# A change to a kernel

A Trainium2 kernel in raw Bass. Each change is traced through the code before it is run; then its result is given, and at the end why.

## The inputs

From the reference program:

~~~python
kernel_name = 'mk_early_fusion_d1_tok_img1024_r4_722d51'
~~~

The reference program's inputs, by name, type and shape:

~~~text
x: float32 [8, 256, 64, 2]
txt: float32 [8, 128, 256]
L0_tok_log_dt: float32 [256]
L0_tok_inv_A_real: float32 [256, 64]
L0_tok_A_imag: float32 [256, 64]
L0_tok_B_ri: float32 [256, 64, 2]
L0_attn_W_ret: float32 [256, 256]
L0_attn_b_ret: float32 [256]
L0_attn_ln1_scale: float32 [256]
L0_attn_ln1_bias: float32 [256]
L0_attn_W1: float32 [256, 1024]
L0_attn_b1: float32 [1024]
L0_attn_W2: float32 [1024, 256]
L0_attn_b2: float32 [256]
L0_attn_ln2_scale: float32 [256]
L0_attn_ln2_bias: float32 [256]
L0_ffn_gate_w: float32 [8, 256]
L0_ffn_we_gate: float32 [8, 256, 256]
L0_ffn_we_up: float32 [8, 256, 256]
L0_ffn_we_down: float32 [8, 256, 256]
L0_ffn_ws_gate: float32 [512, 256]
L0_ffn_ws_up: float32 [512, 256]
L0_ffn_ws_down: float32 [256, 512]
~~~

## The kernel

This version passes the check below. Parts that the changes do not touch are left out, as marked.

~~~python
from contextlib import ExitStack
import math
import concourse.bass as bass
from concourse import mybir
ALU = mybir.AluOpType
ACT = mybir.ActivationFunctionType
AX = mybir.AxisListType
F32 = mybir.dt.float32
FR = mybir.dt.float32r
BF16 = mybir.dt.bfloat16
I32 = mybir.dt.int32
U32 = mybir.dt.uint32
P = 128
B, S_SSM, N_STATE = 8, 256, 64
S_TXT, D = 128, 256
SEQ = S_SSM + S_TXT
TB = SEQ // P
NT = B * TB
DC = D // P
NA, NB = 4, 64
HP = S_SSM // 2
HC = 16
NCHUNK = HP // HC
POOL_CHUNKS = 2
CA = B * NA
F_ATT = 1024
FB = F_ATT // P
NE = 8
EPS = 1e-5
RSQRT_SEED = float(0xdf3759df)
TOK = B * SEQ
TOPK = 2
CAP = math.ceil(1.25 * TOK * TOPK / NE)
HALF = CAP // 2
XP = 120
XT = HALF // XP
I_EXP, I_SH = 256, 512
EB, SB = I_EXP // P, I_SH // P
OUT_OF_RANGE = 1 << 17
UNITS = 2 * NE
# ... lines 41 to 47 stand in the diff
def ssm_phase(nc, io, scratch, per, xs):
    with ExitStack() as ctx:
        sb = lambda name, shape, dt=F32: ctx.enter_context(nc.sbuf_tensor(name, shape, dt))
        sem = lambda name: ctx.enter_context(nc.semaphore(name))
        dt_bc = sb("dt_bc", [P, HP])
        inv_a = sb("inv_a", [P, HP])
        a_im = sb("a_im", [P, HP])
        b_re = sb("b_re", [P, HP])
        b_im = sb("b_im", [P, HP])
        c_in = sb("c_in", [P, 2, HP, B])
        u = sb("u", [P, HP])
        v = sb("v", [P, HP])
        s1 = sb("s1", [P, HP])
        s2 = sb("s2", [P, HP])
        s3 = sb("s3", [P, HP])
        s4 = sb("s4", [P, HP])
        pw_re = sb("pw_re", [P, HP, NB + 1])
        pw_im = sb("pw_im", [P, HP, NB + 1])
        w_re = sb("w_re", [P, HP, NA])
        w_im = sb("w_im", [P, HP, NA])
        g_re = sb("g_re", [P, HP, B])
        g_im = sb("g_im", [P, HP, B])
        gn_re = sb("gn_re", [P, HP, B])
        gn_im = sb("gn_im", [P, HP, B])
        l_re = sb("l_re", [P, HP, B, NA])
        l_im = sb("l_im", [P, HP, B, NA])
        tv = [sb(f"tv{j}", [P, HP * 8]) for j in range(4)]
        tp = [sb(f"tp{j}", [P, HC * 32]) for j in range(4)]
        k_out = sb("k_out", [P, 2, 2, HC * NB // 4])
        psK = ctx.enter_context(nc.psum_tensor("psK", [P, 2, 4, 512], F32))
        ident, raw = per["ident"], per["raw"]
        zero = sb("zero", [P, NE * CAP * D // P // ZERO_PARTS])
        raw_loaded, zero_made, zeroed = sem("raw_loaded"), sem("zero_made"), sem("zeroed")
        ident_made = sem("ident_made")
        loads = [sem(f"ssm_load{j}") for j in range(6)]
        exps = sem("exps")
        base = sem("base")
        dve_c = sem("dve_chain")
        pool_c = sem("pool_chain")
# ... lines 87 to 107 left out
        def tables(eng, link, wait, tmp, k):
# ... lines 109 to 120 left out
            t4 = [x[:, 0:HC * 32].rearrange("p (h c a) -> p h c a", h=HC, c=B) for x in tmp]
            gb = lambda g: g[:, h, :].unsqueeze(3).to_broadcast([P, HC, B, NA])
            wb = lambda w: w[:, h, :].unsqueeze(2).to_broadcast([P, HC, B, NA])
            link(eng.tensor_tensor(t4[0], gb(g_re), wb(w_re), ALU.mult))
            link(eng.tensor_tensor(t4[1], gb(g_im), wb(w_im), ALU.mult))
            link(eng.tensor_tensor(t4[2], gb(gn_re), wb(w_im), ALU.mult))
            link(eng.tensor_tensor(t4[3], gb(gn_im), wb(w_re), ALU.mult))
            wait()
            eng.tensor_tensor(l_re[:, h], t4[0], t4[1], ALU.subtract).then_inc(tab[k], 1)
            link(eng.tensor_tensor(l_im[:, h], t4[2], t4[3], ALU.add))
            wait()
        @block.sync
        def _(sp):
# ... lines 134 to 142 left out
            xs_flat = xs.rearrange("(p r) d -> p (r d)", p=P)
# ... lines 144 to 157 left out
        def _(act):
# ... lines 159 to 162 left out
            for k in range(NCHUNK):
                for half in range(2):
# ... lines 165 to 167 left out
                    nc.scalar.activation(k_out[:, k % 2, half, :], psK[:, half, k % 4, 0:HC * NB // 4], ACT.Copy).then_inc(evac, 1)
        @block.vector
        def _(dve):
# ... lines 171 to 213 left out
            dve.sem_inc(base, 1)
            for k in range(NCHUNK - POOL_CHUNKS):
                tables(V, link, wait, tv, k)
                dve.sem_inc(tab[k], 1)
        @block.gpsimd
        def _(pool):
# ... lines 220 to 231 left out
            for k in range(NCHUNK - POOL_CHUNKS, NCHUNK):
                tables(nc.gpsimd, link, wait, tp, k)
                pool.sem_inc(tab[k], 1)
# ... lines 235 to 250 left out
def ln_stats(V, dve, sem, seen, tiles, st, mv, rstd, nmr, fillers=()):
    n = len(tiles)
    fillers = list(fillers)
    rstd, nmr = rstd[:, 0:n], nmr[:, 0:n]
    diff, total, sq, var, half = (mv[:, j, 0:n] for j in range(5))
    mean_e, sq_e, mean_o, sq_o = (st[:, 0:n, j] for j in (1, 2, 4, 5))
    for j, x in enumerate(tiles):
        V.bn_stats(st[:, j, :], x).then_inc(sem, 1)
    def after_last(k):
        if fillers:
            fillers.pop(0)()
        dve.wait_ge(sem, seen + k)
    after_last(n)
    V.tensor_tensor(diff, mean_e, mean_o, ALU.subtract).then_inc(sem, 1)
    V.tensor_tensor(total, mean_e, mean_o, ALU.add).then_inc(sem, 1)
    V.tensor_tensor(sq, sq_e, sq_o, ALU.add).then_inc(sem, 1)
    after_last(n + 3)
    V.scalar_tensor_tensor(out=diff, in0=diff, scalar=0.25, in1=diff, op0=ALU.mult, op1=ALU.mult).then_inc(sem, 1)
    V.tensor_scalar(sq, sq, 1.0 / D, EPS, ALU.mult, ALU.add).then_inc(sem, 1)
    k = n + 5
    after_last(k)
    V.tensor_tensor(var, sq, diff, ALU.add).then_inc(sem, 1)
    after_last(k + 1)
    V.tensor_scalar(half.bitcast(I32), var.bitcast(I32), 1, None, ALU.logical_shift_right).then_inc(sem, 1)
    after_last(k + 2)
    V.tensor_scalar(rstd.bitcast(U32), half.bitcast(I32), -1.0, RSQRT_SEED, ALU.mult, ALU.add).then_inc(sem, 1)
    k += 3
    for _ in range(3):
        after_last(k)
        V.scalar_tensor_tensor(out=half, in0=rstd, scalar=0.5, in1=rstd, op0=ALU.mult, op1=ALU.mult).then_inc(sem, 1)
        after_last(k + 1)
        V.tensor_tensor(half, half, var, ALU.mult).then_inc(sem, 1)
        after_last(k + 2)
        V.scalar_tensor_tensor(out=rstd, in0=half, scalar=1.5, in1=rstd, op0=ALU.subtract, op1=ALU.mult).then_inc(sem, 1)
        k += 3
    after_last(k)
    V.scalar_tensor_tensor(out=nmr, in0=total, scalar=-0.5, in1=rstd, op0=ALU.mult, op1=ALU.mult).then_inc(sem, 1)
    assert k + 1 == ln_signals(n) and not fillers
def ln_signals(n):
    return n + 18
FILL_B, LOWS_MID, SPLIT_T3, W1_T2 = 0, 4, 7, 4
ONE, TWO = ln_signals(TB), ln_signals(2 * TB)
def attn_phase(nc, io, scratch, per, xs):
    H, zT, ident, gate_w = per["H"], per["zT"], per["ident"], per["gate_w"]
    rz, nmz, rt, scat = per["rz"], per["nmz"], per["route"], per["scattered"]
    lg_rows, ring = rt["lg"], rt["ring"]
    with ExitStack() as ctx:
        sb = lambda name, shape, dt=F32: ctx.enter_context(nc.sbuf_tensor(name, shape, dt))
        sem = lambda name: ctx.enter_context(nc.semaphore(name))
# ... lines 300 to 309 left out
        halves = sb("halves", [P, SEQ])
        primer = sb("primer", [1, 1])
        xn = sb("xn", [P, TB, D])
        xT = sb("xT", [P, DC, SEQ])
        x_hi = sb("x_hi", [P, DC, SEQ], FR)
        x_lo = sb("x_lo", [P, DC, SEQ], FR)
        th = sb("th", [P, DC, SEQ])
        ret = sb("ret", [P, DC, SEQ])
        h1n = sb("h1n", [P, TB, D])
        h1T = [sb(f"h1T{q}", [P, DC, SEQ]) for q in range(2)]
        h1_hi = sb("h1_hi", [P, DC, SEQ], FR)
        h1_lo = sb("h1_lo", [P, DC, SEQ], FR)
        NG = 6
        g = [sb(f"g{j}", [P, SEQ]) for j in range(NG)]
        g_hi = sb("g_hi", [P, FB, SEQ], FR)
        g_lo = sb("g_lo", [P, FB, SEQ], FR)
        r2T = sb("r2T", [P, DC, SEQ])
        n2 = sb("n2", [P, TB, D])
        zn = sb("zn", [P, TB, D])
        lg_feat = sb("lg_feat", [NE, SEQ])
        st = [sb(f"st{j}", [P, 2 * TB, 6]) for j in range(2)]
        mv = [sb(f"mv{j}", [P, 5, 2 * TB]) for j in range(2)]
        rs = [sb(f"rs{j}", [P, 2 * TB]) for j in range(2)]
        nm = [sb(f"nm{j}", [P, 2 * TB]) for j in range(2)]
        pm = lambda name: ctx.enter_context(nc.psum_tensor(name, [P, 2, 512], F32))
        psX, psY, psF, psG = pm("psX"), pm("psY"), pm("psF"), pm("psG")
        rowsY = psY[:].rearrange("p a b -> p (a b)")
        tokY = [rowsY[:, D * t:D * (t + 1)] for t in range(TB)]
        X = psX[:, :, 0:SEQ]
        Y = psY[:, :, 0:SEQ]
        LG = psG[:, 0, 0:TB * NE].rearrange("p (t e) -> p t e", e=NE)
# ... lines 341 to 346 left out
        ln_a, ln_b, kept = sem("ln_a"), sem("ln_b"), sem("kept")
        x_ready, t1, x_copied, x_split = sem("x_ready"), sem("t1"), sem("x_copied"), sem("x_split")
        ret_mm, tanh_done, scan, r_ready = sem("ret_mm"), sem("tanh_done"), sem("scan"), sem("r_ready")
        t2, h1n_ready, t3, h1_copied = sem("t2"), sem("h1n_ready"), sem("t3"), sem("h1_copied")
        h1_hi_s, h1_lo_s = sem("h1_hi_s"), sem("h1_lo_s")
        w1_mm, gelu, g_hi_s, g_lo_s = sem("w1_mm"), sem("gelu"), sem("g_hi_s"), sem("g_lo_s")
        w2_mm, r2, t4, n2_ready = sem("w2_mm"), sem("r2"), sem("t4"), sem("n2_ready")
        n2_scaled, h_biased, h_new = sem("n2_scaled"), sem("h_biased"), sem("h_new")
        z_ready, t5, z_copied = sem("z_ready"), sem("t5"), sem("z_copied")
        made, route, r_exp, counted, prefix = sem("made"), sem("route"), sem("r_exp"), sem("counted"), sem("prefix")
        routed, z_rows = sem("routed_first"), sem("z_rows_first")
        lg_mm, lg_copied, lg_turned, lg_kept = sem("lg_mm"), sem("lg_copied"), sem("lg_turned"), sem("lg_kept")
        block = ctx.enter_context(nc.Block())
        V, A, G, T = nc.vector, nc.scalar, nc.gpsimd, nc.tensor
        Ht = lambda b, t: H[:, bass.ds(b * TB + t, 1), :].rearrange("p o d -> p (o d)")
        Hb = lambda b: H[:, bass.ds(b * TB, TB), :]
        slice_of = lambda x, b: x[:, bass.ds(b * TB, TB)]
# ... lines 364 to 370 left out
        def parts(i):
            if type(i) is not int:
                return (True,) * 5
            return tuple(0 <= i + d < B for d in (0, -1, -2, -3, 1))
        def signals_a(i):
            if type(i) is not int:
                return i * TWO + (2 * ONE - 2 * TWO)
            return sum(ln_signals(TB * (parts(j)[0] + parts(j)[2])) if parts(j)[0] or parts(j)[2] else 0
                       for j in range(i))
        def signals_b(i):
            if type(i) is not int:
                return i * TWO + (3 * ONE - 2 * TWO)
            return ONE + sum(ln_signals(TB * (parts(j)[4] + parts(j)[2])) if parts(j)[4] or parts(j)[2] else 0
                             for j in range(i))
        @block.sync
        def _(sp):
            sp.dma_start(ln2s[:], io["ln2_scale"].to_broadcast([P, D])).then_inc(consts[0], 16)
            for b in range(B):
                for t in range(S_SSM // P):
                    sp.dma_start(H[:, b * TB + t, :], scratch[t * P:(t + 1) * P, b, :]).then_inc(h_loaded, 16)
                sp.dma_start(H[:, b * TB + TB - 1, :], io["txt"][b]).then_inc(h_loaded, 16)
                sp.wait_ge(h_loaded, 16 * TB * (b + 1))
                if b == 0:
                    sp.dma_start(ln2b[:], io["ln2_bias"].to_broadcast([P, D])).then_inc(consts[1], 16)
            sp.wait_ge(w_split, 3)
            sp.wait_ge(half_b, 2)
            sp.wait_ge(w_pool, 2)
            sp.dma_start(raw[:, 0:W_SH], io["sh_w"]).then_inc(next_loaded, 16)
            sp.dma_start(raw[:, W_SH:W_SH + W_EX], io["ex_w"][0]).then_inc(next_loaded, 16)
            sp.wait_ge(next_loaded, 32)
        @block.gpsimd
        def _(pool):
            G.memset(halves[:], 0.5).then_inc(w_pool, 1)
            for e in range(NE):
                G.memset(rt["desc"][:, :, e:e + 1], float(NE - e)).then_inc(made, 1)
            G.memset(rt["ones"][:], 1.0).then_inc(made, 1)
            G.memset(rt["below"][:], 1.0).then_inc(made, 1)
            pool.wait_ge(made, NE + 2)
            G.affine_select(out=rt["below"][:], in_=rt["below"][:], compare_op=ALU.is_gt, fill=0.0, base=0,
                            pattern=[[1, P]], channel_multiplier=-1).then_inc(made, 1)
            pool.wait_ge(w_split, 3)
# ... lines 412 to 417 stand in the diff
                if front:
                    pool.wait_ge(x_ready, f + 1)
# ... lines 420 to 434 stand in the diff
            V.tensor_tensor(ret_w[1][:], ret_raw, ret_w[0][:].bitcast(F32), ALU.subtract).then_inc(half_b, 1)
            dve.wait_ge(w_split, 2)
            V.tensor_tensor(w1[1][:], w1_raw, w1[0][:].bitcast(F32), ALU.subtract).then_inc(half_b, 1)
            dve.wait_ge(consts[2], 16)
            V.tensor_scalar(cols[:, 4, :], cols[:, 0, :], 0.5, None, ALU.mult).then_inc(half_b, 1)
            def g_low(b, f):
                dve.wait_ge(gelu, b * (2 * FB) + (2 * f + 2))
                V.tensor_tensor(g_lo[:, f, :], g[f % NG][:], g_hi[:, f, :].bitcast(F32), ALU.subtract)\
                    .then_inc(g_lo_s, 1)
            def residual(b, q, k):
                dve.wait_ge(w2_mm, b * DC + k + 1)
                V.scalar_tensor_tensor(out=r2T[:, k, :], in0=psG[:, k, 0:SEQ], scalar=cols[:, 3, k:k + 1],
                                       in1=h1T[q][:, k, :], op0=ALU.add, op1=ALU.add).then_inc(r2, 1)
            links = [0]
            def link(ins):
                links[0] += 1
                ins.then_inc(route, 1)
                dve.wait_ge(route, links[0])
            scores, choose, place = router(V, dve, link, rt, 0, ROUTED_FIRST * TB, psX[:, 1, :], r_exp, counted, prefix)
            def x_low(b):
                dve.wait_ge(x_copied, (b + 1) * 2)
                V.tensor_tensor(x_lo[:], X, x_hi[:].bitcast(F32), ALU.subtract).then_inc(x_split, 1)
            def h1_low(b, q, k):
                dve.wait_ge(h1_copied, b * (2 * DC) + (2 * k + 2))
                V.tensor_tensor(h1_lo[:, k, :], h1T[q][:, k, :], h1_hi[:, k, :].bitcast(F32), ALU.subtract).then_inc(h1_lo_s, 1)
            def step(i, q):
                front, mid, tail, last, more = parts(i)
# ... lines 462 to 467 stand in the diff
                        dve.wait_ge(t4, t + 1)
                        tiles += tokY
# ... lines 470 to 476 stand in the diff
                        V.tensor_tensor_scan(ret[:, k, :], halves[:], th[:, k, :], -2.0, ALU.mult, ALU.add).then_inc(scan, 1)
                    dve.wait_ge(scan, (f + 1) * DC)
                    V.scalar_tensor_tensor(out=ret[:], in0=ret[:], scalar=0.25, in1=xT[:], op0=ALU.mult, op1=ALU.add)\
                        .then_inc(r_ready, 1)
                for low in take(LOWS_MID):
                    low()
# ... lines 483 to 495 stand in the diff
                    V.tensor_tensor(Hb(t), Hb(t), n2[:], ALU.add).then_inc(h_new, 1)
                if front or tail:
                    tiles = []
                    if front:
                        dve.wait_ge(t2, f + 1)
                        tiles += tokY
                    if tail:
                        tiles += [Ht(t, j) for j in range(TB)]
                        dve.wait_ge(w_pool, 1)
                        dve.wait_ge(h_new, t + 1)
                    ln_stats(V, dve, ln_a, signals_a(i), tiles, st[0], mv[0], rs[0], nm[0], take(len(lows)))
# ... lines 507 to 512 stand in the diff
                    residual(m, 1 - q, 0)
                if tail:
                    o = TB if front else 0
                    dve.wait_ge(ln_a, signals_a(i) + (TWO if front else ONE))
                    V.tensor_copy(slice_of(rz, t), rs[0][:, o:o + TB])
                    V.tensor_copy(slice_of(nmz, t), nm[0][:, o:o + TB]).then_inc(kept, 1)
                if front:
                    h1_low(f, q, 0)
                if mid:
                    residual(m, 1 - q, 1)
                if front:
                    h1_low(f, q, 1)
            dve.wait_ge(w_pool, 1)
            dve.wait_ge(h_loaded, 16 * TB)
            ln_stats(V, dve, ln_b, 0, [Ht(0, j) for j in range(TB)], st[1], mv[1], rs[1], nm[1])
            x_low(0)
            iterations(dve, step)
        @block.scalar
        def _(act):
            act.dma_start(cols[:, 0:4, :], io["cols"]).then_inc(consts[2], 16)
            act.dma_start(b1[:], io["b1"]).then_inc(consts[3], 16)
            act.dma_start(gate_w[:], io["gate_w"]).then_inc(consts[4], 16)
            A.activation(primer[:], ident[0:1, 0:1], ACT.Gelu_apprx_tanh)
            A.activation(ret_w[0][:], ret_raw, ACT.Copy).then_inc(w_split, 1)
            A.activation(w1[0][:], w1_raw, ACT.Copy).then_inc(w_split, 1)
            A.activation(w2[0][:], w2_raw, ACT.Copy).then_inc(w_split, 1)
            def normalise(out, src, group, j):
                return A.activation(out, src, ACT.Identity, bias=nm[group][:, j:j + 1], scale=rs[group][:, j:j + 1])
            def x_of(b, signals, o):
                act.wait_ge(ln_b, signals)
                if type(b) is not int or b >= 1:
                    act.wait_ge(t1, b)
                for j in range(TB):
                    a = normalise(xn[:, j, :], Ht(b, j), 1, o + j)
                a.then_inc(x_ready, 1)
            def gelu_of(b, f, first):
                act.wait_ge(w1_mm, b * FB + f + 1)
                if f >= NG or not first:
                    act.wait_ge(g_lo_s, b * FB + (f - NG + 1))
                for out in (g[f % NG][:], g_hi[:, f, :]):
                    A.activation(out, psF[:, f % 2, 0:SEQ], ACT.Gelu_apprx_tanh, bias=b1[:, f:f + 1]).then_inc(gelu, 1)
            def x_copies(b):
                act.wait_ge(t1, b + 1)
                A.activation(x_hi[:], X, ACT.Copy).then_inc(x_copied, 1)
                A.activation(xT[:], X, ACT.Copy, bias=0.5).then_inc(x_copied, 1)
            def h1_of(q, k):
                for out in (h1T[q][:, k, :], h1_hi[:, k, :]):
                    A.activation(out, X[:, k, :], ACT.Identity, bias=cols[:, 2, k:k + 1],
                                 scale=cols[:, 1, k:k + 1]).then_inc(h1_copied, 1)
            def step(i, q):
                front, mid, tail, last, more = parts(i)
                f, m, t = i, i - 1, i - 2
                first = type(i) is int and i == 1
                if front:
                    act.wait_ge(ret_mm, f + 1)
                    for k in range(DC):
                        A.activation(th[:, k, :], X[:, k, :], ACT.Tanh, bias=cols[:, 4, k:k + 1], scale=0.5)\
                            .then_inc(tanh_done, 1)
                if mid:
                    for k in range(3):
                        gelu_of(m, k, first)
                if tail:
                    act.wait_ge(ln_b, signals_b(i) + (TWO if more else ONE))
                    for j in range(TB):
                        a = normalise(n2[:, j, :], tokY[j], 1, j)
                    a.then_inc(n2_ready, 1)
                if mid:
                    gelu_of(m, 3, first)
                if more:
                    x_of(f + 1, signals_b(i) + (TWO if tail else ONE), TB if tail else 0)
                if mid:
                    for k in (4, 5):
                        gelu_of(m, k, first)
                if more:
                    x_copies(f + 1)
                if mid:
                    for k in (6, 7):
                        gelu_of(m, k, first)
                if type(i) is int and i == B:
                    z_staging()
                if front:
                    act.wait_ge(ln_a, signals_a(i) + (TWO if tail else ONE))
                    for j in range(TB):
                        a = normalise(h1n[:, j, :], tokY[j], 0, j)
                    a.then_inc(h1n_ready, 1)
                if tail:
                    if not front:
                        act.wait_ge(ln_a, signals_a(i) + ONE)
                    if type(i) is not int or i >= 3:
                        act.wait_ge(t5, t)
                    for j in range(TB):
                        a = normalise(zn[:, j, :], Ht(t, j), 0, (TB if front else 0) + j)
                    a.then_inc(z_ready, 1)
                if front:
                    act.wait_ge(t3, f + 1)
# ... lines 608 to 614 stand in the diff
                if front:
                    h1_of(q, 1)
                if type(i) is int and i == B - 1:
                    act.wait_ge(route, 2)
                    A.activation(rt["sc"][:, 0:ROUTED_FIRST * TB, :], lg_rows[:, 0:ROUTED_FIRST * TB, :], ACT.Exp).then_inc(r_exp, 1)
                    A.activation(primer[:], ident[0:1, 0:1], ACT.Gelu_apprx_tanh)
                if last:
                    act.wait_ge(lg_turned, t)
                    A.activation(lg_rows[:, bass.ds((t - 1) * TB, TB), :], LG, ACT.Copy).then_inc(lg_kept, 1)
            def z_staging():
                for b in range(ROUTED_FIRST):
                    act.wait_ge(kept, b + 1)
                    for j in range(TB):
                        n = b * TB + j
                        a = A.activation(z_staged(ring, b, j), H[:, n, :], ACT.Identity, bias=nmz[:, n:n + 1], scale=rz[:, n:n + 1])
                    a.then_inc(z_rows, 1)
            act.wait_ge(half_b, 3)
            for j in (3, 4):
                act.wait_ge(consts[j], 16)
            x_of(0, ONE, 0)
            x_copies(0)
            iterations(act, step)
        @block.tensor
        def _(pe):
            def to_features(src, ps):
                for t in range(TB):
                    for k in range(DC):
                        mm = T.transpose(ps[:, k, t * P:(t + 1) * P], src[:, t, k * P:(k + 1) * P], ident[:])
                return mm
            def to_tokens(src):
                for t in range(TB):
                    for k in range(DC):
                        mm = T.transpose(rowsY[:, t * D + k * P:t * D + (k + 1) * P], src[:, k, t * P:(t + 1) * P], ident[:])
                return mm
            def product(out, w, cols_, act_hi, act_lo, first, last):
                T.matmul(out, w[0][cols_], act_hi, start=first, stop=False)
                T.matmul(out, w[0][cols_], act_lo, start=False, stop=False)
                return T.matmul(out, w[1][cols_], act_hi, start=False, stop=last)
            def hidden(b, f, first):
                if f >= 2 or not first:
                    pe.wait_ge(gelu, b * (2 * FB) + (2 * f - 2))
                for k in range(DC):
                    mm = product(psF[:, f % 2, 0:SEQ], w1, (slice(None), k, slice(f * P, (f + 1) * P)),
                                 h1_hi[:, k, :], h1_lo[:, k, :], k == 0, k == DC - 1)
                mm.then_inc(w1_mm, 1)
            def down(b, n, ks):
                for k in ks:
                    if n == 0:
                        pe.wait_ge(g_lo_s, b * FB + k + 1)
                    mm = product(psG[:, n, 0:SEQ], w2, (slice(None), k, slice(n * P, (n + 1) * P)),
# ... lines 665 to 667 left out
            def step(i, q):
                front, mid, tail, last, more = parts(i)
                f, m, t = i, i - 1, i - 2
                first = type(i) is int and i == 1
                if front:
                    pe.wait_ge(x_split, f + 1)
                    if mid:
                        pe.wait_ge(h1_copied, f * (2 * DC))
                    for n in range(DC):
                        for k in range(DC):
                            mm = product(psX[:, n, 0:SEQ], ret_w, (slice(None), k, slice(n * P, (n + 1) * P)),
                                         x_hi[:, k, :], x_lo[:, k, :], k == 0, k == DC - 1)
                    mm.then_inc(ret_mm, 1)
                if mid:
                    pe.wait_ge(h1_lo_s, (m + 1) * DC)
                    for k in range(W1_T2):
                        hidden(m, k, first)
                if front:
                    pe.wait_ge(r_ready, f + 1)
                    if tail:
                        pe.wait_ge(n2_ready, t + 1)
                    to_tokens(ret).then_inc(t2, 1)
                if mid:
                    for k in range(W1_T2, 5):
                        hidden(m, k, first)
                if more:
                    pe.wait_ge(x_ready, f + 2)
                    if front:
                        pe.wait_ge(tanh_done, (f + 1) * DC)
                    to_features(xn, psX).then_inc(t1, 1)
                if mid:
                    if tail:
                        pe.wait_ge(r2, m * DC)
                    if parts(i - 1)[3]:
                        pe.wait_ge(lg_kept, t - 1)
                    hidden(m, 5, first)
                    down(m, 0, range(0, 3))
                    hidden(m, 6, first)
                    down(m, 0, range(3, 5))
                    hidden(m, 7, first)
                    down(m, 0, range(5, 8))
                    if type(i) is int and i == B:
                        pe.wait_ge(counted, 1)
                        places(T, psX[:, 1, :], rt, 0, ROUTED_FIRST * TB).then_inc(prefix, 1)
                    down(m, 1, range(0, SPLIT_T3))
                if front:
                    pe.wait_ge(h1n_ready, f + 1)
                    if more:
                        pe.wait_ge(x_split, f + 2)
                    to_features(h1n, psX).then_inc(t3, 1)
# ... lines 718 to 725 stand in the diff
                        pe.wait_ge(r2, m * DC + 1)
                    else:
                        pe.wait_ge(lg_kept, t - 1)
                    for k in range(DC):
                        mm = T.matmul(psG[0:NE, 0, 0:SEQ], gate_w[:, k, :], zT[:, k, bass.ds((t - 1) * SEQ, SEQ)],
                                      start=(k == 0), stop=(k == DC - 1))
                    mm.then_inc(lg_mm, 1)
                if last:
# ... lines 734 to 741 stand in the diff
                if last:
                    for j in range(TB):
                        mm = T.transpose(LG[:, j, :], lg_feat[:, j * P:(j + 1) * P], ident[0:NE, 0:NE])
                    mm.then_inc(lg_turned, 1)
            pe.wait_ge(half_b, 2)
            pe.wait_ge(consts[4], 16)
            pe.wait_ge(w_pool, 2)
            pe.wait_ge(x_ready, 1)
            to_features(xn, psX).then_inc(t1, 1)
            iterations(pe, step)
def route_buffers(sb):
    row = lambda name, dt=F32: sb(name, [P, NT, NE], dt)
    col = lambda name: sb(name, [P, NT])
    return dict(
        lg=row("lg"), sc=row("sc"), tmp=row("r_tmp"), oh=[row(f"oh{k}") for k in range(TOPK)], desc=row("desc"),
        cnt=row("cnt", BF16), below=sb("below", [P, P], BF16), ones=sb("ones", [P, P], BF16),
        mx=col("r_max"), sm=col("r_sum"), den=col("r_den"),
        top=[col(f"top{k}") for k in range(TOPK)], who=[col(f"who{k}") for k in range(TOPK)],
        pos=[col(f"pos{k}") for k in range(TOPK)], keep=[col(f"keep{k}") for k in range(TOPK)],
        wgt=[col(f"wgt{k}") for k in range(TOPK)],
        slot_in=sb("slot_in", [P, TOPK, NT], U32), slot_out=sb("slot_out", [P, TOPK, NT], U32),
        ring=[sb(f"ring{q}", [P, TB, TOPK, D]) for q in range(2)])
def router(V, dve, link, rt, t0, t1, ps, exp_done, counted, prefix):
    n = t1 - t0
    row = lambda name: rt[name][:, t0:t1, :]
    col = lambda x: x[:, t0:t1]
    bc = lambda x: col(x).unsqueeze(2).to_broadcast([P, n, NE])
    lg, sc, tmp = row("lg"), row("sc"), row("tmp")
    oh = [x[:, t0:t1, :] for x in rt["oh"]]
    sm, den = rt["sm"], rt["den"]
    top, who, pos, keep, wgt = (rt[x] for x in ("top", "who", "pos", "keep", "wgt"))
    def scores():
        link(V.tensor_reduce(col(rt["mx"]), lg, AX.X, ALU.max))
        link(V.tensor_tensor(lg, lg, bc(rt["mx"]), ALU.subtract))
    def choose():
        dve.wait_ge(exp_done, 1)
        link(V.tensor_reduce(col(sm), sc, AX.X, ALU.add))
        link(V.reciprocal(col(sm), col(sm)))
        link(V.tensor_tensor(sc, sc, bc(sm), ALU.mult))
        for k in range(TOPK):
            link(V.tensor_reduce(col(top[k]), sc, AX.X, ALU.max))
            link(V.tensor_tensor(tmp, sc, bc(top[k]), ALU.is_equal))
            link(V.tensor_tensor(tmp, tmp, row("desc"), ALU.mult))
            link(V.tensor_reduce(col(who[k]), tmp, AX.X, ALU.max))
            link(V.tensor_tensor(oh[k], tmp, bc(who[k]), ALU.is_equal))
            if k == 0:
                link(V.scalar_tensor_tensor(out=sc, in0=oh[0], scalar=-2.0, in1=sc, op0=ALU.mult, op1=ALU.add))
        V.tensor_tensor(row("cnt"), oh[0], oh[1], ALU.add).then_inc(counted, 1)
        link(V.tensor_tensor(col(den), col(top[0]), col(top[1]), ALU.add))
        link(V.tensor_scalar(col(den), col(den), 1e-20, None, ALU.add))
        link(V.reciprocal(col(den), col(den)))
    def place(k):
        dve.wait_ge(prefix, 1)
        p, kp, w = col(pos[k]), col(keep[k]), col(wgt[k])
        link(V.tensor_tensor(tmp, oh[k], ps[:, 0:n * NE].rearrange("p (t e) -> p t e", e=NE), ALU.mult))
        link(V.tensor_reduce(p, tmp, AX.X, ALU.add))
        link(V.tensor_scalar(kp, p, float(CAP), None, ALU.is_lt))
        link(V.scalar_tensor_tensor(out=p, in0=col(who[k]), scalar=-float(CAP), in1=p, op0=ALU.mult, op1=ALU.add))
        link(V.tensor_scalar(p, p, float(NE * CAP), None, ALU.add))
        link(V.tensor_tensor(p, p, kp, ALU.mult))
        link(V.tensor_tensor(w, col(top[k]), col(den), ALU.mult))
        link(V.tensor_tensor(w, w, kp, ALU.mult))
        link(V.tensor_copy(rt["slot_out"][:, k, t0:t1], p))
        link(V.tensor_scalar(kp, kp, -float(OUT_OF_RANGE), float(OUT_OF_RANGE), ALU.mult, ALU.add))
        link(V.tensor_tensor(rt["slot_in"][:, k, t0:t1], p, kp, ALU.add))
    return scores, choose, place
def places(T, ps, rt, t0, t1):
    n, cnt = t1 - t0, rt["cnt"]
    mm = T.matmul(ps[:, 0:n * NE], rt["below"][:], cnt[:, t0:t1, :].rearrange("p t e -> p (t e)"), start=True, stop=False)
    for t in range(t1 - 1):
        a = max(t + 1, t0) - t0
        mm = T.matmul(ps[:, a * NE:n * NE], rt["ones"][:], cnt[:, t:t + 1, :].to_broadcast([P, n - a, NE]),
                      start=False, stop=(t == t1 - 2))
    return mm
def z_staged(ring, b, t):
    return ring[b % 2][:, t, (b // 2) % 2, :]
def scatter(G, xs, ring, slot_in, b, done):
    for t in range(TB):
        for k in range(TOPK):
            G.indirect_dma_start(
                out=xs[:, :], out_offset=bass.IndirectOffsetOnAxis(ap=slot_in[:, k, b * TB + t:b * TB + t + 1], axis=0),
                in_=z_staged(ring, b, t), in_offset=None,
                bounds_check=NE * CAP - 1, oob_is_err=False).then_inc(done[b % 4], 16)
def moe_phase(nc, io, per, xs, eo, out):
    H, zT, ident, raw, rt = per["H"], per["zT"], per["ident"], per["raw"], per["route"]
    rz, nmz, ring, scat = per["rz"], per["nmz"], rt["ring"], per["scattered"]
    slot_in, slot_out, wgt = rt["slot_in"], rt["slot_out"], rt["wgt"]
    with ExitStack() as ctx:
        sb = lambda name, shape, dt=F32: ctx.enter_context(nc.sbuf_tensor(name, shape, dt))
        sem = lambda name: ctx.enter_context(nc.semaphore(name))
        ps = lambda name, n: ctx.enter_context(nc.psum_tensor(name, [P, n, 512], F32))
        psGU, psX, psO = ps("psGU", 4), ps("psT", 2), ps("psO", 2)
# ... lines 834 to 843 left out
        a_hi = sb("a_hi", [P, 2 * SB * SEQ], FR)
        a_lo = sb("a_lo", [P, 2 * SB * SEQ], FR)
# ... lines 846 to 850 left out
        routed, z_rows = sem("routed"), sem("z_rows")
# ... lines 852 to 861 left out
        V, A, G, T = nc.vector, nc.scalar, nc.gpsimd, nc.tensor
# ... lines 863 to 866 left out
        zT_of = lambda b: zT[:, :, b * SEQ:(b + 1) * SEQ]
        flat_h = H[:].rearrange("p t d -> p (t d)")
        Hb = lambda b: flat_h[:, b * TB * D:(b + 1) * TB * D]
        z_ring = lambda b, t: z_staged(ring, b, t)
        xs_rows = xs.rearrange("(e t p) d -> e p t d", p=XP, t=2 * XT)
# ... lines 872 to 874 left out
        exists = lambda i, r: type(i) is not int or 0 <= unit(i, r) < UNITS
# ... lines 876 to 887 left out
        def a_at(blk, width):
            slot = blk % (2 * SB if width == SEQ else 2 * EB)
# ... lines 890 to 893 left out
        def _(sp):
# ... lines 895 to 904 left out
            for q in range(4):
                sp.wait_ge(scat[q], 16 * TB * TOPK * (B // 4))
            load_tokens(0, 0, False)
            load_tokens(1, 1, False)
            for u in range(UNITS):
                e = u // 2 + 2
                if u % 2 == 0 and e < NE:
# ... lines 912 to 920 left out
        def _(pool):
            for b in range(SCATTERED_FIRST, B):
                if b == ROUTED_FIRST:
                    pool.wait_ge(routed, 1)
                if b >= ROUTED_FIRST:
                    pool.wait_ge(z_rows, b - ROUTED_FIRST + 1)
                scatter(G, xs, ring, slot_in, b, scat)
            for q in range(2):
                pool.wait_ge(y_stored[q], 16 * (UNITS // 2))
            for b in range(B):
                if b >= 2:
                    pool.wait_ge(comb, TB * TOPK * (b - 1))
                for t in range(TB):
                    for k in range(TOPK):
                        G.indirect_dma_start(
                            out=ring[b % 2][:, t, k, :], out_offset=None,
                            in_=eo[:, :], in_offset=bass.IndirectOffsetOnAxis(ap=slot_out[:, k, b * TB + t:b * TB + t + 1], axis=0))\
                            .then_inc(gath[b % 2], 16)
        @block.vector
        def _(dve):
# ... lines 941 to 945 left out
            scores, choose, place = router(V, dve, link, rt, ROUTED_FIRST * TB, NT, psX[:, 1, :], r_exp, counted, prefix)
# ... lines 947 to 953 left out
            def hidden_s(b, j):
                blk = block_s(b) + j
                hidden(blk, blk % 2, a_at(blk, SEQ), SEQ)
            def x_low_s(b):
                q = job_s(b) % 2
                dve.wait_ge(xhi_ready, job_s(b) + 1)
                V.tensor_tensor(x_lo[q][:, :, 0:SEQ], zT_of(b), x_hi[q][:, :, 0:SEQ].bitcast(F32), ALU.subtract)\
                    .then_inc(xlo_ready, 1)
            def x_low_e(i, r):
                q = job_q(r)
                dve.wait_ge(xhi_ready, job_e(i, r) + 1)
                V.tensor_tensor(x_lo[q][:], psX[:, :, 0:HALF], x_hi[q][:].bitcast(F32), ALU.subtract).then_inc(xlo_ready, 1)
            def add(b):
                dve.wait_ge(rows_ready, job_s(b) + 1)
                if b >= ROUTED_FIRST:
                    dve.wait_ge(z_rows, b - ROUTED_FIRST + 1)
# ... lines 970 to 976 left out
            def combine(b):
                dve.wait_ge(gath[b % 2], 16 * TB * TOPK * (b // 2 + 1))
                dve.wait_ge(rows_read, job_s(b) + 1)
                for k in range(TOPK):
                    if k:
                        dve.wait_ge(comb, TB * (TOPK * b + k))
                    for t in range(TB):
                        i = b * TB + t
                        V.scalar_tensor_tensor(out=H[:, i, :], in0=ring[b % 2][:, t, k, :], scalar=wgt[k][:, i:i + 1],
# ... lines 986 to 990 left out
            choose()
            hidden_s(0, 0)
            place(0)
            place(1)
            dve.sem_inc(routed, 1)
# ... lines 996 to 1037 left out
        def _(act):
            def shared_weights(a, b):
                A.activation(sh_w[0][:, a:b], sh_raw[:, a:b], ACT.Copy).then_inc(sh_hi, 1)
            def expert_weights(i, r):
# ... lines 1042 to 1044 left out
                if type(i) is not int or unit(i, r) >= 2:
                    act.wait_ge(ex_loaded[q], (i + (r // 4 if q == 0 else r // 4 + 1)) * 16)
                A.activation(ex_w[q][0][:], ex_raw[q], ACT.Copy).then_inc(ex_hi, 1)
            def z_of(b):
                act.wait_ge(scat[b % 4], 16 * TB * TOPK * (b // 4))
                for t in range(TB):
                    i = b * TB + t
                    a = A.activation(z_ring(b, t), H[:, i, :], ACT.Identity, bias=nmz[:, i:i + 1], scale=rz[:, i:i + 1])
                a.then_inc(z_rows, 1)
            def silu(blk, par, w, first=False):
# ... lines 1055 to 1057 left out
                A.activation(silu_g[par][:, 0:w], psGU[:, 2 * par, 0:w], ACT.Silu).then_inc(silu_ready, 1)
            def x_high_s(b):
# ... lines 1060 to 1062 left out
                A.activation(x_hi[q][:, :, 0:SEQ], zT_of(b), ACT.Copy).then_inc(xhi_ready, 1)
            def x_high_e(i, r):
                act.wait_ge(turned, unit(i, r) + 1)
                A.activation(x_hi[job_q(r)][:], psX[:, :, 0:HALF], ACT.Copy).then_inc(xhi_ready, 1)
            def silu_s(b, j):
                blk = block_s(b) + j
                silu(blk, blk % 2, SEQ, blk < 2)
            def y_of(i, r):
                act.wait_ge(rows_ready, job_e(i, r) + 1)
                act.wait_ge(y_stored[r % 2], (i * 2 + r // 2) * 16)
                A.activation(y_out[r % 2][:].rearrange("p t d -> p (t d)"), rowsO[0:XP, 0:XT * D], ACT.Copy).then_inc(rows_read, 1)
# ... lines 1074 to 1077 left out
            A.activation(rt["sc"][:, ROUTED_FIRST * TB:, :], rt["lg"][:, ROUTED_FIRST * TB:, :], ACT.Exp).then_inc(r_exp, 1)
# ... lines 1079 to 1115 left out
        def _(pe):
            def product(out, w, at, hi, lo, first, last):
                T.matmul(out, w[0][at], hi, start=first, stop=False)
                T.matmul(out, w[0][at], lo, start=False, stop=False)
                return T.matmul(out, w[1][at], hi, start=False, stop=last)
# ... lines 1121 to 1129 left out
            def down_rows(job, last_blk, n, ws, tiles, rows, cols_):
                wd = [down(x, n) for x in ws]
                pe.wait_ge(alo_ready, last_blk + 1)
                if type(job) is not int or job >= 1:
                    pe.wait_ge(rows_read, job)
                for t in range(tiles):
# ... lines 1136 to 1142 left out
            def hidden_s(b, j):
                blk = block_s(b) + j
                hidden(blk, blk % 2, j, job_s(b) % 2, I_SH, SEQ, sh_w, blk < 2)
            def down_s(b):
                blk = block_s(b)
                down_rows(job_s(b), blk + SB - 1, I_SH, sh_w, TB, P, [a_at(blk + k, SEQ) for k in range(SB)])
            def turn(i, r):
# ... lines 1150 to 1154 left out
                for t in range(XT):
                    for k in range(DC):
                        mm = T.transpose(psX[:, k, t * XP:(t + 1) * XP], xin[q][:, (r % 2) * XT + t, k * P:(k + 1) * P],
# ... lines 1158 to 1172 left out
            places(T, psX[:, 1, :], rt, ROUTED_FIRST * TB, NT).then_inc(prefix, 1)
# ... lines 1174 to 1197 left out
def fusion_program(nc, log_dt, inv_a, a_im, b_ri, c_ri, txt, raw_w, cols, b1, ln2_scale, ln2_bias, gate_w,
# ... lines 1199 to 1202 left out
    xs = nc.dram_tensor("expert_rows", (NE * CAP, D), F32, kind="Internal").ap()
    eo = nc.dram_tensor("expert_out", (NE * CAP, D), F32, kind="Internal").ap()
    with ExitStack() as ctx:
        sb = lambda name, shape, dt=F32: ctx.enter_context(nc.sbuf_tensor(name, shape, dt))
        per = dict(ident=sb("ident", [P, P]), raw=sb("raw", [P, W_SH + W_EX]), H=sb("H", [P, NT, D]))
        ssm_phase(nc, io, scratch, per, xs)
        per.update(zT=sb("zT", [P, DC, TOK]), gate_w=sb("gate_w", [P, DC, NE]), rz=sb("rz", [P, NT]), nmz=sb("nmz", [P, NT]))
        per.update(route=route_buffers(sb), scattered=[ctx.enter_context(nc.semaphore(f"scattered{q}")) for q in range(4)])
        attn_phase(nc, io, scratch, per, xs)
        moe_phase(nc, io, per, xs, eo, out)
# ... lines 1213 to 1216 left out
def kernel(**inputs):
# ... lines 1218 to 1226 left out
    laid = dict(
# ... lines 1228 to 1238 left out
        gate_w=_blocks(ffn("gate_w").T).reshape(P, DC, NE),
        sh_w=swiglu(ffn("ws_gate"), ffn("ws_up"), ffn("ws_down")),
        ex_w=np.stack([swiglu(ffn("we_gate")[e], ffn("we_up")[e], ffn("we_down")[e]) for e in range(NE)]),
# ... lines 1242 to 1248 left out
    args.append(nc.dram_tensor("out_0", (B, SEQ, D), F32, kind="ExternalOutput").ap())
# ... lines 1250 to 1252 left out
~~~

## The check

Each version is built for the chip and then run in the instruction-level simulator with its race detector on. The run must end, and the outputs must be finite and agree with the reference within bounds. A version can fail by a data race, a semaphore race, a deadlock, NaN or inf, wrong values, a read of memory that it has not written, or a refusal by the build. The simulator fills memory that was never written with NaN and refuses most reads of bytes that still belong to an earlier tile.

## Change 1, to the kernel above

~~~diff
--- before.py
+++ after.py
@@ -41,7 +41,7 @@
 W_EX = 2 * DC * I_EXP + EB * D
 W_SH = 2 * DC * I_SH + SB * D
 ROUTED_FIRST = 4
-SCATTERED_FIRST = 2
+SCATTERED_FIRST = 3
 SH_FIRST = 3
 ZERO_PARTS = 10
 assert XT * XP == HALF and 2 * HALF == CAP
@@ -412,6 +412,9 @@
             G.tensor_tensor(w2[1][:], w2_raw, w2[0][:].bitcast(F32), ALU.subtract).then_inc(w_pool, 1)
             pool.wait_ge(consts[0], 16)
             pool.wait_ge(consts[1], 16)
+            def scatter_rows(b):
+                pool.wait_ge(z_rows, b + 1)
+                scatter(G, xs, ring, rt["slot_in"], b, scat)
             def step(i, q):
                 front, mid, tail, last, more = parts(i)
                 f, m, t = i, i - 1, i - 2
@@ -420,15 +423,16 @@
                     pool.wait_ge(consts[1], 16)
                     G.tensor_tensor(Hb(f), Hb(f), ln2b[:].unsqueeze(1).to_broadcast([P, TB, D]), ALU.add)\
                         .then_inc(h_biased, 1)
+                if type(i) is int and i == B + 1:
+                    pool.wait_ge(routed, 1)
+                    scatter_rows(0)
                 if tail:
                     pool.wait_ge(n2_ready, t + 1)
                     G.tensor_tensor(n2[:], n2[:], ln2s[:].unsqueeze(1).to_broadcast([P, TB, D]), ALU.mult)\
                         .then_inc(n2_scaled, 1)
             iterations(pool, step)
-            pool.wait_ge(routed, 1)
-            for b in range(SCATTERED_FIRST):
-                pool.wait_ge(z_rows, b + 1)
-                scatter(G, xs, ring, rt["slot_in"], b, scat)
+            for b in range(1, SCATTERED_FIRST):
+                scatter_rows(b)
         @block.vector
         def _(dve):
             dve.wait_ge(w_split, 1)
@@ -462,6 +466,9 @@
                 f, m, t = i, i - 1, i - 2
                 lows = [lambda k=k: g_low(m, k) for k in range(FB)] if mid else []
                 take = lambda n: [lows.pop(0) for _ in range(n if mid else 0)]
+                if type(i) is int and i == B:
+                    dve.wait_ge(made, NE + 3)
+                    choose()
                 if tail or more:
                     tiles = []
                     if tail:
@@ -470,7 +477,7 @@
                     if more:
                         dve.wait_ge(h_loaded, (f + 2) * (16 * TB))
                         tiles += [Ht(f + 1, j) for j in range(TB)]
-                    ln_stats(V, dve, ln_b, signals_b(i), tiles, st[1], mv[1], rs[1], nm[1], take(FILL_B))
+                    ln_stats(V, dve, ln_b, signals_b(i), tiles, st[1], mv[1], rs[1], nm[1], take(FILL_B if more else 4))
                 if front:
                     for k in range(DC):
                         dve.wait_ge(tanh_done, f * DC + (k + 1))
@@ -483,13 +490,6 @@
                 if type(i) is int and i == B - 1:
                     dve.wait_ge(lg_kept, ROUTED_FIRST)
                     scores()
-                if type(i) is int and i == B:
-                    dve.wait_ge(made, NE + 3)
-                    choose()
-                if type(i) is int and i == B + 1:
-                    place(0)
-                    place(1)
-                    dve.sem_inc(routed, 1)
                 if tail:
                     dve.wait_ge(n2_scaled, t + 1)
                     dve.wait_ge(h_biased, t + 1)
@@ -507,6 +507,10 @@
                 else:
                     for low in take(len(lows)):
                         low()
+                if type(i) is int and i == B:
+                    place(0)
+                    place(1)
+                    dve.sem_inc(routed, 1)
                 if more:
                     x_low(f + 1)
                 if mid:
@@ -608,7 +612,7 @@
                     h1_of(q, 0)
                 if tail:
                     act.wait_ge(t5, t + 1)
-                    A.activation(zT[:, :, bass.ds(t * SEQ, SEQ)], Y, ACT.Copy).then_inc(z_copied, 1)
+                    A.activation(zT[:, :, bass.ds(t * SEQ, SEQ)], Y if front else X, ACT.Copy).then_inc(z_copied, 1)
                 if last:
                     act.wait_ge(lg_mm, t)
                     A.activation(lg_feat[:], psG[0:NE, 0, 0:SEQ], ACT.Copy).then_inc(lg_copied, 1)
@@ -718,8 +722,12 @@
                 if mid:
                     down(m, 1, range(SPLIT_T3, 8))
                 if tail:
+                    if not front:
+                        pe.wait_ge(routed, 1)
+                        if not mid:
+                            pe.wait_ge(z_copied, t)
                     pe.wait_ge(z_ready, t + 1)
-                    to_features(zn, psY).then_inc(t5, 1)
+                    to_features(zn, psY if front else psX).then_inc(t5, 1)
                 if last:
                     pe.wait_ge(z_copied, t)
                     if mid:
@@ -734,8 +742,10 @@
                     pe.wait_ge(lg_copied, t)
                 if mid:
                     pe.wait_ge(r2, (m + 1) * DC)
-                    if tail:
+                    if tail and front:
                         pe.wait_ge(z_copied, t + 1)
+                    elif tail:
+                        pe.wait_ge(n2_ready, t + 1)
                     elif front:
                         pe.wait_ge(h1n_ready, f + 1)
                     to_tokens(r2T).then_inc(t4, 1)
~~~

### Trace

1. Hunks in order.
- `SCATTERED_FIRST` 2 to 3: scatters of batches 0 to 2 are issued in the attention phase, the rest in the MoE phase; semaphores `scat[0..2]`.
- Pool gets `scatter_rows(b)` (`z_rows`, `ring`, `slot_in`). Batch 0 is scattered inside the step `i == B + 1`, batches 1 and 2 after the iterations.
- DVE: `choose()` moves to the head of step `i == B` (`made`, `r_exp`, `counted`, `route`).
- DVE: the fillers of the `ln_b` statistics become `take(FILL_B if more else 4)` (`gelu`, `g_lo`, `g_lo_s`).
- DVE: the old `choose`/`place` block goes; `place(0)`, `place(1)` and `sem_inc(routed, 1)` come late in step `i == B`.
- ACT: the `zT` copy reads `Y if front else X`.
- PE: without `front`, `zn` is turned into `psX` after waits on `routed` and, without `mid`, `z_copied`.
- PE: the guard of `to_tokens(r2T)` becomes `n2_ready` when there is a tail and no front.

2. Steps in which the changes act. `parts(i)` gives front 0<=i<8, mid 0<=i-1<8, tail 0<=i-2<8, last 0<=i-3<8, more 0<=i+1<8.
- i=6: all five true.
- i=7: front, mid, tail, last true; more false, since i+1 = 8.
- i=8: mid (m=7), tail (t=6), last; no front, no more.
- i=9: tail (t=7), last. i=10: last only.
The body of `iterations` is left out, but the tests `type(i) is int and i == B - 1` on DVE and ACT mark step 7 as meant to be unrolled. With a non-integer i, `parts` gives all five true, so a step without `more` has to be an integer step.

3. `SCATTERED_FIRST`: is a ring slot overwritten too early? `z_staged` takes `ring[b % 2][:, t, (b // 2) % 2, :]`, so batches 0 to 3 use four distinct slots. `z_staging` fills all four at step 8, with one `z_rows` increment each. The MoE `z_of(b)` waits `scat[b % 4]` at 96 for b of 4 and more. Moving batch 2 to an earlier place leaves `scat[2]` with the same total. This closes on the distinct slots and on that wait.

4. Pool at step 9: `wait_ge(routed, 1)`, `wait_ge(z_rows, 1)`, then the scatter, then the `n2` scaling for t=7. `routed` now comes from DVE at step 8, and `z_rows` from ACT at step 8, which needs `kept` of batches 0 to 3, all produced by step 5. Neither depends on Pool's step 9. The semaphores named `routed` and `z_rows` are both made in this phase. No cycle through this place.

5. `choose()` at the head of step 8: it waits `made` at NE+3 = 11 (8 + 2 + 1 Pool increments) and `r_exp`, which ACT raises near the end of its step 7 after `route` at 2, that is, after DVE's `scores()` in step 7. DVE gets past step 7 without `choose`, so this is forward-ordered, provided that step 7 itself completes.

6. The filler hunk at step 7. `more` is false, so the count is 4 where it was `FILL_B` = 0. With mid true, `take(4)` pops `g_low(6, 0)` to `g_low(6, 3)`. Does each find its `gelu` count while the statistics are still open?
`after_last` runs one filler before its own wait: `fillers.pop(0)()`, then `dve.wait_ge(sem, seen + k)`. With `tiles = tokY`, n = 3:
- first call: filler f=0, `gelu >= 6*16 + 2 = 98`;
- three ops, second call: f=1, `gelu >= 100`;
- two ops, third call: f=2, `gelu >= 102`;
- the `var` op, fourth call: f=3, `gelu >= 104`.
By the fourth call DVE has issued 3 + 3 + 2 + 1 = 9 of the `ln_signals(3)` = 21 increments of `ln_b`.

7. Who raises `gelu` to 104? Only `gelu_of`, twice per f. Six batches of 8 features (0 to 5) give 96. ACT in step 7 does the `Tanh` part, then `for k in range(3): gelu_of(m, k, first)`, which brings 102. Next comes
`act.wait_ge(ln_b, signals_b(i) + (TWO if more else ONE))`
with ONE = 21, since more is false, and only after the normalise of `n2` does it reach `gelu_of(m, 3, first)`. The wait asks for all 21 increments of this group; DVE has made 9 and stands at `gelu >= 104`. Could ACT's later instruction overtake? The Trainium skill's PSUM page states that the ScalarE and VectorE queues are strict FIFO, and a wait on the engine's stream stops what follows it. So ACT waits on DVE, and DVE waits on ACT.

8. Can anything else break the cycle? `signals_b(7)` is the exact total of earlier groups: ONE for the prologue plus the sums over j < 7. `ln_b` is incremented only by the prologue and by the statistics of each step on DVE, so the missing 12 increments can come only from behind the blocked filler. PE has `hidden(6, 3)` done before this point (it needs `gelu` at 96 + 4 = 100), but PE never touches `gelu`. The earlier gelu waits, 98 to 102, are met, so exactly the fourth filler fails; three would have been reachable. The cycle stands on every schedule.

9. Is step 7 really reached without an earlier fault? For i <= 6 `more` is true, so the count is `FILL_B` = 0. The `zT` copy keeps `Y`, and PE's `psY` path keeps its form because front is true. `choose`, `place` and Pool's scatter are absent until 8 or 9. So all steps before 7 run the old stream, and in step 7 itself the other hunks are inert: `if tail and front` keeps `z_copied`.

10. Remaining places, had step 8 been reached. `places` writes `psX[:, 1, :]` on PE; `place` reads it on DVE, and each `link` waits its instruction out before `sem_inc(routed, 1)`. PE waits `routed` before `to_features(zn, psX)`, so the bank is free of the reader. At i=9 PE waits `z_copied` at 7, which covers ACT's read of `X` for t=6. `to_tokens(r2T)` at i=8 overwrites `psY`; `n2_ready` at 7 follows ACT's normalise, which itself follows the DVE statistics. These orders close. Step 8 has the same filler count and the same ACT order, so the cycle would occur there as well (`gelu` 120 wanted against 118).

11. Weighing. The new PSUM use of `psX` and the early scatter are ordered by `routed`, `z_copied` and `z_rows`. The filler count is the fault: at i=7 DVE blocks on `gelu` 104 inside the statistics that ACT must see complete before it can produce that count. It is certain on every schedule and comes before every other new access. The forecast is that the run stops in a deadlock in step 7.

Verdict before the run: it deadlocks (chance of passing: 2 in 100).

### Result

The version deadlocked.

~~~text
DeadlockException: Deadlock detected!
simulate(): machine quiescent with 22 timeline(s) still parked — deadlock:
  core 0 I-1302: parked on SemWait { wait: SyncWait { sync_type: semaphore, id: 168, ant_name: Some("n2_ready"), wait_mode: sem_ge_imm, wait_value: Some(6), wait_reg: None }, receive_overhead_ns: 35 }
  core 0 I-2315: parked on SemWait { wait: SyncWait { sync_type: semaphore, id: 162, ant_name: Some("gelu"), wait_mode: sem_ge_imm, wait_value: Some(104), wait_reg: None }, receive_overhead_ns: 7 }
[cut]
~~~

## Trying a fix

Steps 6 and 7 found it: the printed `gelu` wait for 104 is the fourth filler, `g_low(6, 3)`, while `gelu_of(m, k, first)` has raised only 102. The `n2_ready` wait for 6 lies downstream. The repair caps fillers at three, also curing batch 7's 120 against 118.

~~~diff
--- before.py
+++ after.py
@@ -478,5 +478,5 @@
                         dve.wait_ge(h_loaded, (f + 2) * (16 * TB))
                         tiles += [Ht(f + 1, j) for j in range(TB)]
-                    ln_stats(V, dve, ln_b, signals_b(i), tiles, st[1], mv[1], rs[1], nm[1], take(FILL_B if more else 4))
+                    ln_stats(V, dve, ln_b, signals_b(i), tiles, st[1], mv[1], rs[1], nm[1], take(FILL_B if more else 3))
                 if front:
                     for k in range(DC):
~~~

Three fillers ask for at most 102 in step 7 and 118 in step 8, counts ACT reaches before its `ln_b` wait. `LOWS_MID` then takes features 3 to 6, behind `r_ready` and the finished statistics, so PE can supply them; feature 7 fills `ln_a`. The risk is a fault hidden behind the deadlock, in the `psX` reuse or the early scatter; the printed waits `routed`, `z_copied` and `z_rows` appear to order both. Chance of passing: 88 in 100.

The patched version passed the check.

The run confirms that three fillers let every step finish, and that the moved scatter, `choose`/`place` and `psX` path pass together; no hunk ran alone, and the patched version was not run on a chip. The patch cures the fault and gives up only one of the four early fillers: `g_low` for feature 3 moves to the `LOWS_MID` group. In the forecast, "behind `r_ready`" holds for step 7 alone; step 8 has no front.

## Why change 1 failed

The deciding rule comes from the code, together with in-order waiting: a filler placed in the statistics may wait only for a count that ACT reaches before its own wait for those statistics to be complete. In the first kernel `FILL_B` = 0 protected these lines, since no filler ran inside the `ln_b` statistics. A chip would hang on the same cycle (not run).

The trace in hindsight. Steps 6 and 7 decided it, and their counts hold when recounted. Step 8's "PE never touches `gelu`" is too strong: `hidden` waits on it, as that step itself uses, but PE never raises it, which is what the argument needs.

Step 2 rested on the left-out `iterations` and inferred integer steps from the printed `type(i) is int` tests; the reported 104 fits i=7. Step 10's closings on `psX` and `psY` never ran in the failing version. The patched version keeps the `psX` path and the early scatter and passes, which supports them without testing the chip. The trace named step 8 as a second occurrence; the same edited line removes it.

To carry over. When waits are moved as fillers into a sequence that another in-order engine must see complete, compute each filler's wait value and compare it with what that engine has issued before its own wait on the sequence.
